# A change to a kernel

A Trainium2 kernel in Tile for eight cores. Each change is traced through the code before it is run; then its result is given, and at the end why.

## The inputs

From the reference program:

~~~python
kernel_name = 'mk_pixart_seq_d1_seqx_r8_355142'
~~~

The reference program's inputs, by name, type and shape, before any split over the cores:

~~~text
x: bfloat16 [32, 128, 128]
cond_1024: bfloat16 [32, 128]
ctx_1024: bfloat16 [32, 77, 128]
L0_xcond_W_mod: bfloat16 [128, 768]
L0_xcond_b_mod: bfloat16 [768]
L0_xcond_W_qkv: bfloat16 [128, 384]
L0_xcond_b_qkv: bfloat16 [384]
L0_xcond_W_proj: bfloat16 [128, 128]
L0_xcond_b_proj: bfloat16 [128]
L0_xcond_W_qc: bfloat16 [128, 128]
L0_xcond_b_qc: bfloat16 [128]
L0_xcond_W_kvc: bfloat16 [128, 256]
L0_xcond_b_kvc: bfloat16 [256]
L0_xcond_W_cproj: bfloat16 [128, 128]
L0_xcond_b_cproj: bfloat16 [128]
L0_xcond_W_mlp1: bfloat16 [128, 512]
L0_xcond_b_mlp1: bfloat16 [512]
L0_xcond_W_mlp2: bfloat16 [512, 128]
L0_xcond_b_mlp2: bfloat16 [128]
~~~

## The kernel

This version passes the check below.

~~~python
import numpy as np
import ml_dtypes
from concourse import mybir
from concourse.replica_groups import get_dma_mask_from_physical, logical_to_physical_core_id, CoreAddress
BF = mybir.dt.bfloat16
F32 = mybir.dt.float32
I32 = mybir.dt.int32
ALU = mybir.AluOpType
ACT = mybir.ActivationFunctionType
AX = mybir.AxisListType
ET = mybir.EngineType
B, N, H, S, NH, HD, MLP = 4, 128, 128, 77, 16, 8, 512
G = J = 4
EPS = 1e-6
SCALE = HD ** -0.5
SAFE = 1e24
def input_shard_spec():
    s = ("core_a", "core_b", "hbm")
    return {"x": (s, None, None), "cond_1024": (s, None), "ctx_1024": (s, None, None)}
LAT = {"pe": 200, "act": 200, "dve": 150, "pool": 90, "dma": 0}
BANKS = 8
class Op:
    __slots__ = ("alts", "fn", "deps", "succ", "banks", "fresh", "rank", "start", "end", "eng", "bias", "name")
class Bank:
    def __init__(self):
        self.left, self.phys = 0, None
class Plan:
    def __init__(self):
        self.ops, self.wr, self.rd, self.given = [], {}, {}, {}
    def bank(self):
        return Bank()
    def input(self, key, t):
        self.given[key] = t
    def add(self, alts, fn, r=(), w=(), banks=(), bias=0, name=""):
        o = Op()
        o.alts, o.fn, o.banks, o.bias, o.name = alts, fn, list(banks), bias, name
        o.deps, o.succ, o.start, o.fresh = set(), [], None, []
        t0 = 0
        for b in o.banks:
            if b.left == 0:
                o.fresh.append(b)
            b.left += 1
        for k in list(r):
            if k in self.wr:
                o.deps |= set(self.wr[k])
            else:
                t0 = max(t0, self.given[k])
            self.rd.setdefault(k, []).append(o)
        for k in list(w):
            o.deps |= set(self.rd.get(k, [])) | set(self.wr.get(k, []))
            self.wr[k], self.rd[k] = [o], []
        o.deps.discard(o)
        o.end = t0
        for d in o.deps:
            d.succ.append(o)
        self.ops.append(o)
        return o
    def solve(self):
        for o in reversed(self.ops):
            e, c = min(o.alts, key=lambda a: a[1])
            o.rank = c + o.bias + max((s.rank - s.bias + LAT[e] for s in o.succ), default=0) + 0
        free = {"pe": 0, "act": 0, "dve": 0, "pool": 0}
        last_tab = [None]
        bank_free = [0.0] * BANKS
        in_use = [False] * BANKS
        todo = [o for o in self.ops]
        left = {o: len(o.deps) for o in self.ops}
        ready = [o for o in self.ops if left[o] == 0]
        order = []
        while ready:
            best = None
            avail = sorted(bank_free[i] for i in range(BANKS) if not in_use[i])
            for o in ready:
                t = o.end
                if o.fresh:
                    if len(o.fresh) > len(avail):
                        continue
                    t = max(t, avail[len(o.fresh) - 1])
                for e, c in o.alts:
                    s = max([t, free[e]] + [d.start[1] + (LAT[d.eng] if d.eng != e or e != "pe" else 0) for d in o.deps])
                    key = (max(s, free[e]), -o.rank)
                    cand = (s, o, e, c)
                    if best is None:
                        best = {}
                    best.setdefault(o, []).append(cand)
            assert best, "no PSUM bank left"
            per = {}
            for o, cs in best.items():
                s, _, e, c = min(cs, key=lambda a: a[0] + a[3])
                per.setdefault(e, []).append((s, o, c))
            pick = None
            for e, lst in per.items():
                t0 = min(a[0] for a in lst)
                win = [a for a in lst if a[0] <= t0 + WINDOW[e]]
                a = max(win, key=lambda a: a[1].rank)
                if pick is None or a[0] < pick[0]:
                    pick = (a[0], a[1], e, a[2])
            s, o, e, c = pick
            for b in o.fresh:
                i = min((i for i in range(BANKS) if not in_use[i]), key=lambda i: bank_free[i])
                b.phys, in_use[i] = i, True
            o.start, o.eng = (s, s + c), e
            free[e] = s + c
            for b in o.banks:
                b.left -= 1
                if b.left == 0:
                    in_use[b.phys], bank_free[b.phys] = False, s + c + LAT[e]
            order.append(o)
            ready.remove(o)
            for n in o.succ:
                left[n] -= 1
                if left[n] == 0:
                    ready.append(n)
        assert len(order) == len(self.ops)
        return sorted(order, key=lambda o: o.start[0])
WINDOW = {"pe": 60, "act": 60, "dve": 40, "pool": 40}
class Direct:
    def __init__(self, run):
        self.run, self.n = run, 0
    def bank(self):
        b = Bank()
        b.phys, self.n = self.n % BANKS, self.n + 1
        return b
    def add(self, alts, fn, r=(), w=(), banks=(), bias=0, name=""):
        self.run(alts[0][0], fn, banks)
def kernel(tc, ins, outs):
    nc = tc.nc
    W = {k[len("L0_xcond_"):]: v for k, v in ins.items() if k.startswith("L0_xcond_")}
    cst_dram = nc.inline_tensor(np.eye(128, dtype=np.float32).astype(ml_dtypes.bfloat16), name="cst_table")
    with (
        tc.sbuf_pool(name="w", bufs=1) as wp,
        tc.psum_pool(name="ps", bufs=1) as ps,
    ):
        gath = wp.tile([128, 8, B, H], BF, name="gath")
        with tc.collective(replica_groups=[list(range(8))], shared_outs=[gath[:]], sems=B) as cc:
            body(tc, nc, outs[0], ins, W, cst_dram, wp, ps, gath, cc)
def dve_c(n, k=65):
    return n / 0.96 + k
def act_c(n, k=51):
    return n / 1.2 + k
def body(tc, nc, out, ins, W, cst_dram, wp, ps, gath, cc):
    pe, dve, act, pool = nc.tensor, nc.vector, nc.scalar, nc.gpsimd
    act.preload_act_table_set("natural_log_exp_and_others")
    E = {"pe": pe, "dve": dve, "act": act, "pool": pool}
    bank_tiles = [ps.tile([128, 512], F32, name=f"bank{i}") for i in range(BANKS)]
    def tl(shape, dt, name):
        return wp.tile(shape, dt, name=name)
    def mm(o, l, r, start=True, stop=True):
        pe.matmul(o, lhsT=l, rhs=r, start=start, stop=stop, skip_group_check=True)
    x = tl([128, B, H], BF, "x")
    cnd = tl([B, H], BF, "cnd")
    ctx = tl([S, B, H], BF, "ctx")
    cst = tl([128, 128], BF, "cst")
    wmod = tl([128, 6 * H], BF, "wmod")
    wqkv = tl([128, 3 * H], BF, "wqkv")
    wkvc = tl([128, 2 * H], BF, "wkvc")
    wproj = tl([128, H], BF, "wproj")
    wqc = tl([128, H], BF, "wqc")
    wcp = tl([128, H], BF, "wcp")
    w1 = tl([128, MLP], BF, "w1")
    w2 = tl([128, 4, H], BF, "w2")
    brow = {}
    e0 = tl([128, 128], BF, "e0")
    ones = tl([128, 128], BF, "ones")
    for k, n in (("b_mod", 768), ("b_qkv", 384), ("b_kvc", 256), ("b_proj", 128), ("b_qc", 128),
                 ("b_cproj", 128), ("b_mlp2", 128), ("b_mlp1", 512)):
        brow[k] = tl([128, n], BF, k)
        dve.memset(brow[k][:], 0.0)
        if k == "b_mod":
            dve.memset(e0[:], 0.0)
            dve.memset(e0[0:1, :], 1.0)
            dve.memset(ones[:], 1.0)
    epsc = tl([128, 1], F32, "epsc")
    dve.memset(epsc[:], EPS)
    mhalf = tl([128, 1], F32, "mhalf")
    dve.memset(mhalf[:], -0.5)
    def bsl(k, a=0, n=128):
        return brow[k][:, a:a + n]
    def bias_load(eng, k):
        eng.dma_start(out=brow[k][0:1, :], in_=W[k][:].unsqueeze(0))
    nc.sync.dma_start(out=x[:], in_=ins["x"].rearrange("b n h -> n b h"))
    act.dma_start(out=cnd[:], in_=ins["cond_1024"][:, :])
    act.dma_start(out=cst[:], in_=cst_dram[:, :])
    nc.sync.dma_start(out=wmod[:], in_=W["W_mod"][:, :])
    act.dma_start(out=wqkv[:], in_=W["W_qkv"][:, :])
    nc.sync.dma_start(out=ctx[:], in_=ins["ctx_1024"].rearrange("b s h -> s b h"))
    nc.sync.dma_start(out=wkvc[:], in_=W["W_kvc"][:, :])
    nc.sync.dma_start(out=wproj[:], in_=W["W_proj"][:, :])
    bias_load(pool, "b_mod")
    bias_load(pool, "b_qkv")
    bias_load(nc.sync, "b_kvc")
    bias_load(nc.sync, "b_proj")
    nc.sync.dma_start(out=wqc[:], in_=W["W_qc"][:, :])
    nc.sync.dma_start(out=wcp[:], in_=W["W_cproj"][:, :])
    bias_load(nc.sync, "b_qc")
    bias_load(nc.sync, "b_cproj")
    nc.sync.dma_start(out=w2[:], in_=W["W_mlp2"].rearrange("(c p) h -> p c h", p=128))
    bias_load(nc.sync, "b_mlp2")
    nc.sync.dma_start(out=w1[:], in_=W["W_mlp1"][:, :])
    bias_load(nc.sync, "b_mlp1")
    ident = cst[:, :]
    wkm_t = tl([128, J * 136], BF, "wkm")
    wkcm_t = tl([128, J * 136], BF, "wkcm")
    vp = tl([128, B, NH, HD + 1], BF, "vp")
    vcp = tl([S, B, NH, HD + 1], BF, "vcp")
    rows = tl([128, 2 * B + 1, H], BF, "rows")
    pool.memset(wkm_t[:], 0.0)
    pool.memset(wkcm_t[:], 0.0)
    pool.memset(vp[:], 1.0)
    pool.memset(vcp[:], 1.0)
    pool.memset(rows[:], 0.0)
    wkm = wkm_t[:, 0:512].rearrange("p (j c) -> p j c", j=J)
    wkcm = wkcm_t[:, 0:512].rearrange("p (j c) -> p j c", j=J)
    def masked_fill(t, src):
        dst = t[:].rearrange("p (j r) -> p j r", j=J)[:, :, 0:128].rearrange("p j (g r) -> p j g r", g=G)[:, :, :, 0:HD]
        return lambda e, _: E[e].tensor_copy(dst, src.rearrange("p (g j d) -> p j g d", g=G, j=J))
    ex = tl([128, B], F32, "ex")
    cT = tl([128, B], BF, "cT")
    cTr = tl([128, B, 128], BF, "cTr")
    mod = tl([128, 4, B], F32, "mod")
    xh = tl([128, B, H], BF, "xh")
    xnT = tl([128, B, N], BF, "xnT")
    qT = tl([128, B, N], BF, "qT")
    km = tl([128, B, J, N], BF, "km")
    ch = tl([S, B, H], BF, "ch")
    ctxT = tl([128, B, S], BF, "ctxT")
    kcm = tl([128, J, B, S], BF, "kcm")
    gates = tl([128, 2, B, H], BF, "gates")
    wpg = tl([128, B, H], BF, "wpg")
    w2g = tl([128, B, 4, H], BF, "w2g")
    vbs = tl([128, 2], BF, "vbs")
    pt = tl([128, 2, B, G, J * 128], BF, "pt")
    rec = tl([128, 2, B, NH], F32, "rec")
    okb = tl([128, 2, 2, B, NH], BF, "okb")
    on = tl([128, 2, B, NH, HD], BF, "on")
    oT = tl([128, 2, B, N], BF, "oT")
    x1 = tl([128, B, H], F32, "x1")
    x2 = tl([128, B, H], F32, "x2")
    xh2 = tl([128, 2, B, H], BF, "xh2")
    xt2 = tl([128, B, N], BF, "xt2")
    qc = tl([128, B, N], BF, "qc")
    xt3 = tl([128, B, N], BF, "xt3")
    hs = tl([128, B, 4, 128], BF, "hs")
    y = tl([128, B, H], BF, "y")
    st = tl([128, 4, B, 6], F32, "st")
    mv = tl([128, 4, B, 2], F32, "mv")
    rs = tl([128, 4, B], F32, "rs")
    ve = tl([128, 4, B], F32, "ve")
    flag = tl([1, 1], I32, "flag")
    ngm = tl([128, G, J], BF, "ngm")
    dg = tl([128, NH, 128], BF, "dg")
    def f32(bk, *shape):
        n = int(np.prod(shape))
        v = bank_tiles[bk.phys][:, 0:n]
        if len(shape) == 2:
            v = v.rearrange("p (a b) -> p a b", a=shape[0])
        return v
    def bf(bk, *shape):
        n = int(np.prod(shape))
        v = bank_tiles[bk.phys][:].bitcast(BF)[:, 0:n]
        if len(shape) == 2:
            v = v.rearrange("p (a b) -> p a b", a=shape[0])
        return v
    def copy(e, o, i):
        (act.copy if e == "act" else E[e].tensor_copy)(o, i)
    def flexc(n):
        return [("dve", dve_c(n)), ("act", act_c(n))]
    P128 = 75
    def lnorm_stats(p, i, b, src, key, P=128):
        p.add([("dve", 202)], lambda e, _: dve.bn_stats(out=st[0:P, i, b], in_=src), r=[key], w=[("st", i, b)], name=f"st{i}{b}")
        p.add([("dve", 75)], lambda e, _: dve.bn_aggr(out=mv[0:P, i, b], in_=st[0:P, i, b]), r=[("st", i, b)], w=[("mv", i, b)])
    def rstd_act(p, i, bs, P=128):
        a, b = bs[0], bs[-1] + 1
        def f(e, _):
            act.activation(ve[0:P, i, a:b], mv[0:P, i, a:b, 1], ACT.Ln, bias=epsc[0:P, :])
        p.add([("act", 190)], f, r=[("mv", i, k) for k in bs], w=[("ve", i, k) for k in bs])
        p.add([("act", 97)], lambda e, _: act.activation(rs[0:P, i, a:b], ve[0:P, i, a:b], ACT.Exp, scale=-0.5),
              r=[("ve", i, k) for k in bs], w=[("rs", i, k) for k in bs])
    def rstd_pool(p, i, b):
        p.add([("dve", 69)], lambda e, _: dve.tensor_scalar(out=ve[:, i, b:b + 1], in0=mv[:, i, b, 1:2], scalar1=EPS, scalar2=None, op0=ALU.add),
              r=[("mv", i, b)], w=[("ve", i, b)])
        p.add([("pool", 505)], lambda e, _: pool.tensor_tensor(out=rs[:, i, b:b + 1], in0=ve[:, i, b:b + 1], in1=mhalf[:], op=ALU.pow),
              r=[("ve", i, b)], w=[("rs", i, b)], name=f"pow{i}{b}")
    def normalize(p, alts, i, b, o, src, skey, okey, P=128):
        p.add(alts, lambda e, _: E[e].tensor_scalar(out=o, in0=src, scalar1=mv[0:P, i, b, 0:1], scalar2=rs[0:P, i, b:b + 1],
                                                    op0=ALU.subtract, op1=ALU.mult), r=[skey, ("mv", i, b), ("rs", i, b)], w=[okey],
              name=f"norm{i}{b}")
    def modulation(p):
        k = p.bank()
        p.add([("pe", 60)], lambda e, bk: pe.transpose(bf(bk[0], B), cnd[:], cst[0:B, 0:B]), r=["cnd", "cst"], w=["cps"], banks=[k])
        p.add([("act", 54)], lambda e, bk: act.activation(ex[:], bf(bk[0], B), ACT.Exp, scale=-1.0), r=["cps"], w=["ex"], banks=[k])
        p.add([("dve", 69)], lambda e, _: dve.tensor_scalar(out=ex[:], in0=ex[:], scalar1=1.0, scalar2=None, op0=ALU.add), r=["ex"], w=["ex2"])
        p.add([("dve", 85)], lambda e, _: dve.reciprocal(ex[:], ex[:]), r=["ex2"], w=["ex3"])
        p.add([("dve", 69)], lambda e, bk: dve.tensor_tensor(out=cT[:], in0=bf(bk[0], B), in1=ex[:], op=ALU.mult),
              r=["ex3", "cps"], w=["cT"], banks=[k])
        m = p.bank()
        def f(e, bk):
            mps = f32(bk[0], 4, B)
            for i, ch_ in enumerate((0, 1, 3, 4)):
                mm(mps[:, i], wmod[:, ch_ * H:(ch_ + 1) * H], cT[:], stop=False)
                if ch_ in (1, 4):
                    mm(mps[:, i], e0[:], ones[:, 0:B], start=False, stop=False)
                mm(mps[:, i], bsl("b_mod", ch_ * H), e0[:, 0:1].to_broadcast([128, B]), start=False)
        p.add([("pe", 300)], f, r=["cT", "wmod", "b_mod"], w=["mps"], banks=[m])
        p.add([("dve", 85)], lambda e, bk: dve.tensor_copy(mod[:], f32(bk[0], 4, B)), r=["mps"], w=["mod"], banks=[m], name="mod")
    def transpose_to(p, src, skey, okey, evac, alts, r=(), name=""):
        k = p.bank()
        p.add([("pe", P128)], lambda e, bk: pe.transpose(bf(bk[0], 128), src, ident), r=[skey, "cst"], w=[okey + ("ps",)], banks=[k],
              name="T" + name)
        p.add(alts, lambda e, bk: evac(e, bf(bk[0], 128)), r=[okey + ("ps",)] + list(r), w=[okey], banks=[k], name="tev" + name)
    def affine(e, o, i, s, t):
        if e == "act":
            act.activation(o, i, ACT.Identity, scale=s, bias=t)
        else:
            E[e].tensor_scalar(out=o, in0=i, scalar1=s, scalar2=t, op0=ALU.mult, op1=ALU.add)
    def front(p, b):
        normalize(p, [("dve", 223)], 0, b, xh[:, b], x[:, b], "x", ("xh", b))
        transpose_to(p, xh[:, b], ("xh", b), ("xnT", b), lambda e, i: affine(e, xnT[:, b], i, mod[:, 1, b:b + 1], mod[:, 0, b:b + 1]),
                     [("dve", 252), ("act", 343)], r=["mod"], name=f"x{b}")
        k = p.bank()
        def fk(e, bk):
            for j in range(J):
                mm(f32(bk[0], J, 128)[:, j], wkm[:, j], xnT[:, b])
        p.add([("pe", 4 * P128)], fk, r=[("xnT", b), "wkm"], w=[("kps", b)], banks=[k])
        p.add(flexc(512), lambda e, bk: copy(e, km[:, b], f32(bk[0], J, 128)), r=[("kps", b)], w=[("km", b)], banks=[k], name=f"km{b}")
        q = p.bank()
        def fq(e, bk):
            mm(f32(bk[0], 128), wqkv[:, 0:H], xnT[:, b], stop=False)
            mm(f32(bk[0], 128), bsl("b_qkv"), e0[:], start=False)
        p.add([("pe", 2 * P128)], fq, r=[("xnT", b), "wqkv", "b_qkv"], w=[("qps", b)], banks=[q])
        p.add(flexc(128), lambda e, bk: copy(e, qT[:, b], f32(bk[0], 128)), r=[("qps", b)], w=[("qT", b)], banks=[q], name=f"qT{b}")
    def front_v(p, b):
        v = p.bank()
        p.add([("pe", P128)], lambda e, bk: mm(f32(bk[0], 128), xnT[:, b], wqkv[:, 2 * H:3 * H]), r=[("xnT", b), "wqkv"], w=[("vps", b)], banks=[v])
        p.add(flexc(128), lambda e, bk: copy(e, vp[:, b, :, 0:HD], f32(bk[0], NH, HD)), r=[("vps", b)], w=[("vp", b)], banks=[v], name=f"vp{b}")
    def scores(p, i, b, q, keys, nk, rk, safe):
        ss = [p.bank() for _ in range(G)]
        for half in range(2):
            gs = (2 * half, 2 * half + 1)
            def f(e, bk, gs=gs):
                for j in range(J):
                    for n, g in enumerate(gs):
                        r = slice(32 * g, 32 * g + 32)
                        mm(f32(bk[n], 512)[0:nk, j * 128:(j + 1) * 128], keys(j)[r], q[r], start=j == 0, stop=j == J - 1)
            p.add([("pe", 4 * P128 + 160)], f, r=rk, w=[("S", i, b, g) for g in gs], banks=[ss[g] for g in gs], name=f"S{i}{b}{half}")
        if safe:
            for g in range(G):
                r = slice(32 * g, 32 * g + 32)
                k = p.bank()
                def f(e, bk, r=r, g=g):
                    fp = f32(bk[0], J, 128)
                    for j in range(J):
                        mm(fp[:, j, 0:nk], q[r], keys(j)[r])
                    dve.tensor_reduce(out=ngm[:, g], in_=fp[:, :, 0:nk], axis=AX.X, op=ALU.max, negate=True)
                p.add([("pe", 0)], f, banks=[k])
            def f(e, bk):
                dve.tensor_tensor(out=dg[:], in0=ident.unsqueeze(1).to_broadcast([128, NH, 128]),
                                  in1=ngm[:].rearrange("p g j -> p (g j)").unsqueeze(2).to_broadcast([128, NH, 128]), op=ALU.mult)
                for g in range(G):
                    mm(f32(bk[g], 512)[0:nk, :], ones[:, 0:nk], dg[:, 4 * g:4 * g + 4].rearrange("p j n -> p (j n)"), start=False)
            p.add([("dve", 0)], f, banks=ss)
        for g in range(G):
            p.add([("act", act_c(512))], lambda e, bk, g=g: act.activation(pt[0:nk, i, b, g], f32(bk[0], 512)[0:nk, :], ACT.Exp, scale=SCALE),
                  r=[("S", i, b, g)], w=[("pt", i, b, g)], banks=[ss[g]], name=f"exp{i}{b}{g}")
    def values(p, i, b, v, nk, vk, check):
        o = p.bank()
        for g in range(G):
            def f(e, bk, g=g):
                op = f32(bk[0], NH, HD + 1)
                for h in range(4 * g, 4 * g + 4):
                    mm(op[:, h], pt[0:nk, i, b, g, (h % 4) * 128:(h % 4 + 1) * 128], v[:, h])
            p.add([("pe", 110)], f, r=[("pt", i, b, g), vk], w=[("O", i, b, g)], banks=[o], name=f"PV{i}{b}{g}")
        ok = [("O", i, b, g) for g in range(G)]
        p.add([("dve", 165)], lambda e, bk: dve.reciprocal(rec[:, i, b], f32(bk[0], NH, HD + 1)[:, :, HD]), r=ok, w=[("rec", i, b)], banks=[o],
              name=f"rec{i}{b}")
        p.add([("dve", 202)], lambda e, bk: dve.tensor_tensor(out=on[:, i, b], in0=f32(bk[0], NH, HD + 1)[:, :, 0:HD],
                                                              in1=rec[:, i, b].unsqueeze(2).to_broadcast([128, NH, HD]), op=ALU.mult),
              r=ok + [("rec", i, b)], w=[("on", i, b)], banks=[o], name=f"on{i}{b}")
        if check:
            for s, (lim, cmp) in enumerate(((1 / SAFE, ALU.is_ge), (SAFE, ALU.is_le))):
                p.add([("pool", 130)], lambda e, _, s=s, lim=lim, cmp=cmp: pool.tensor_scalar(
                    out=okb[:, s, i, b], in0=rec[:, i, b], scalar1=lim, scalar2=None, op0=cmp), r=[("rec", i, b)], w=[("okb", s, i, b)])
        transpose_to(p, on[:, i, b].rearrange("p h d -> p (h d)"), ("on", i, b), ("oT", i, b), lambda e, t: copy(e, oT[:, i, b], t),
                     [("dve", 131), ("act", 158)], name=f"o{i}{b}")
    def residual(p, n, b, o, prev, pkey, pairs, bias, rk):
        k = p.bank()
        def f(e, bk):
            pp = f32(bk[0], 128)
            mm(pp, e0[:], bias, stop=False)
            for i, (l, w) in enumerate(pairs):
                mm(pp, l, w, start=False, stop=i == len(pairs) - 1)
        p.add([("pe", (len(pairs) + 1) * P128)], f, r=rk, w=[("rp", n, b)], banks=[k], name=f"proj{n}{b}")
        p.add([("dve", 202)], lambda e, bk: dve.tensor_tensor(out=o, in0=f32(bk[0], 128), in1=prev, op=ALU.add),
              r=[("rp", n, b), pkey], w=[("x", n, b)], banks=[k], name=f"add{n}{b}")
    def self_scores(p, b, safe=False):
        scores(p, 0, b, qT[:, b], lambda j: km[:, b, j], N, [("qT", b), ("km", b)], safe)
    def self_out(p, b, check=True):
        values(p, 0, b, vp[:, b], N, ("vp", b), check)
        residual(p, 1, b, x1[:, b], x[:, b], "x", [(oT[:, 0, b], wpg[:, b])], rows[:, b], [("oT", 0, b), "wpg", "rows_a"])
    def ln2(p, i, b, src, key):
        lnorm_stats(p, i, b, src, key)
        rstd_pool(p, i, b)
        normalize(p, [("dve", 256)], i, b, xh2[:, i - 2, b], src, key, ("xh2", i, b))
    def cross_scores(p, b, safe=False):
        ln2(p, 2, b, x1[:, b], ("x", 1, b))
        transpose_to(p, xh2[:, 0, b], ("xh2", 2, b), ("xt2", b), lambda e, t: copy(e, xt2[:, b], t), [("dve", 131), ("act", 158)], name=f"l2{b}")
        k = p.bank()
        def f(e, bk):
            mm(f32(bk[0], 128), bsl("b_qc"), e0[:], stop=False)
            mm(f32(bk[0], 128), wqc[:], xt2[:, b], start=False)
        p.add([("pe", 2 * P128)], f, r=[("xt2", b), "wqc", "b_qc"], w=[("qcp", b)], banks=[k])
        p.add(flexc(128), lambda e, bk: copy(e, qc[:, b], f32(bk[0], 128)), r=[("qcp", b)], w=[("qc", b)], banks=[k], name=f"qc{b}")
        scores(p, 1, b, qc[:, b], lambda j: kcm[:, j, b], S, [("qc", b), "kcm"], safe)
    def cross_out(p, b, check=True):
        values(p, 1, b, vcp[:, b], S, "vcp", check)
        residual(p, 2, b, x2[:, b], x1[:, b], ("x", 1, b), [(oT[:, 1, b], wcp[:])], rows[:, 2 * B], [("oT", 1, b), "wcp", "rows_c"])
    def mlp(p, b):
        ln2(p, 3, b, x2[:, b], ("x", 2, b))
        transpose_to(p, xh2[:, 1, b], ("xh2", 3, b), ("xt3", b), lambda e, t: affine(e, xt3[:, b], t, mod[:, 3, b:b + 1], mod[:, 2, b:b + 1]),
                     [("dve", 252), ("act", 343)], name=f"l3{b}")
        k = p.bank()
        def f(e, bk):
            for c in range(4):
                mm(f32(bk[0], 4, 128)[:, c], bsl("b_mlp1", c * 128), ones[:], stop=False)
                mm(f32(bk[0], 4, 128)[:, c], w1[:, c * 128:(c + 1) * 128], xt3[:, b], start=False)
        p.add([("pe", 8 * P128)], f, r=[("xt3", b), "w1", "b_mlp1"], w=[("hp", b)], banks=[k], name=f"mlp1{b}")
        first = p.ops and b == 0 if isinstance(p, Plan) else False
        exps = [("pt", 1, k, g) for k in range(B) for g in range(G)] if isinstance(p, Plan) else []
        p.add([("act", act_c(512) + (1300 if first else 0))],
              lambda e, bk: act.activation(hs[:, b].rearrange("p c n -> p (c n)"), f32(bk[0], 512), ACT.Gelu_apprx_tanh),
              r=[("hp", b)] + exps, w=[("hs", b)], banks=[k], name=f"gelu{b}")
        residual(p, 3, b, y[:, b], x2[:, b], ("x", 2, b), [(hs[:, b, c], w2g[:, b, c]) for c in range(4)], rows[:, B + b],
                 [("hs", b), ("w2g", b), "rows_m"])
    def context(p):
        for b in range(B):
            lnorm_stats(p, 1, b, ctx[:, b], "ctx", S)
        rstd_act(p, 1, list(range(B)), S)
        for b in range(B):
            normalize(p, [("pool", 770), ("dve", 223)], 1, b, ch[:, b], ctx[:, b], "ctx", ("ch", b), S)
        k = p.bank()
        def f(e, bk):
            for b in range(B):
                pe.transpose(bf(bk[0], B, 128)[:, b, 0:S], ch[:, b], cst[0:S, 0:S])
        p.add([("pe", 4 * P128)], f, r=[("ch", b) for b in range(B)] + ["cst"], w=["ctp"], banks=[k])
        p.add([("dve", 225), ("act", act_c(308))], lambda e, bk: copy(e, ctxT[:], bf(bk[0], B, 128)[:, :, 0:S]), r=["ctp"], w=["ctxT"], banks=[k])
        ctxTf = ctxT[:].rearrange("p b s -> p (b s)")
        for j in range(J):
            k = p.bank()
            p.add([("pe", 200)], lambda e, bk, j=j: mm(f32(bk[0], B * S), wkcm[:, j], ctxTf), r=["ctxT", "wkcm"], w=[("kcp", j)], banks=[k])
            p.add(flexc(B * S), lambda e, bk, j=j: copy(e, kcm[:, j].rearrange("p b s -> p (b s)"), f32(bk[0], B * S)),
                  r=[("kcp", j)], w=[("kcm", j)], banks=[k])
        p.wr["kcm"] = sum([p.wr[("kcm", j)] for j in range(J)], [])
        k = p.bank()
        def f(e, bk):
            for b in range(B):
                mm(f32(bk[0], B, H)[0:S, b], ctxT[:, b], wkvc[:, H:2 * H])
        p.add([("pe", 4 * P128)], f, r=["ctxT", "wkvc"], w=["vcps"], banks=[k])
        p.add(flexc(512), lambda e, bk: copy(e, vcp[:, :, :, 0:HD], f32(bk[0], 512)[0:S].rearrange("p (b h d) -> p b h d", b=B, h=NH)),
              r=["vcps"], w=["vcp"], banks=[k])
    def gate(p, i, ch_):
        k = p.bank()
        def f(e, bk):
            gp = f32(bk[0], B, H)
            for b in range(B):
                mm(gp[:, b], cTr[:, b], wmod[:, ch_ * H:(ch_ + 1) * H], stop=False)
                mm(gp[:, b], e0[:], bsl("b_mod", ch_ * H), start=False)
        p.add([("pe", 8 * P128)], f, r=["cTr", "wmod", "b_mod"], w=[("gp", i)], banks=[k])
        p.add(flexc(512), lambda e, bk: copy(e, gates[:, i].rearrange("p b h -> p (b h)"), f32(bk[0], 512)), r=[("gp", i)], w=[("gate", i)],
              banks=[k], name=f"gate{i}")
    def gates_(p):
        p.add([("pool", 550), ("dve", 335)], lambda e, _: E[e].tensor_copy(cTr[:], cT[:].unsqueeze(2).to_broadcast([128, B, 128])), r=["cT"], w=["cTr"])
        gate(p, 0, 2)
        p.add([("pool", 1107), ("dve", 335)], lambda e, _: E[e].tensor_tensor(
            out=wpg[:], in0=gates[:, 0], in1=wproj[:].unsqueeze(1).to_broadcast([128, B, H]), op=ALU.mult), r=[("gate", 0), "wproj"], w=["wpg"])
        k = p.bank()
        def f(e, bk):
            mm(f32(bk[0], 2)[:, 0:1], bsl("b_qkv", 2 * H), e0[:, 0:1])
            mm(f32(bk[0], 2)[:, 1:2], bsl("b_kvc", H), e0[:, 0:1])
        p.add([("pe", 60)], f, r=["b_qkv", "b_kvc"], w=["vb"], banks=[k])
        p.add([("dve", 67)], lambda e, bk: dve.tensor_copy(vbs[:], f32(bk[0], 2)), r=["vb"], w=["vbs"], banks=[k])
        r = p.bank()
        def f(e, bk):
            rp = f32(bk[0], 2, H)
            mm(rp[0:1, 0], vbs[:, 0:1], wproj[:], stop=False)
            mm(rp[0:1, 0], e0[:, 0:1], bsl("b_proj"), start=False)
            mm(rp[0:1, 1], vbs[:, 1:2], wcp[:], stop=False)
            mm(rp[0:1, 1], e0[:, 0:1], bsl("b_cproj"), start=False)
        p.add([("pe", 4 * P128)], f, r=["vbs", "wproj", "wcp", "b_proj", "b_cproj"], w=["rp"], banks=[r])
        p.add([("dve", 600)], lambda e, bk: dve.tensor_tensor(
            out=rows[0:1, 0:B], in0=gates[0:1, 0], in1=f32(bk[0], 2, H)[0:1, 0:1].to_broadcast([1, B, H]), op=ALU.mult),
            r=["rp", ("gate", 0)], w=["rows_a"], banks=[r])
        p.add(flexc(128), lambda e, bk: copy(e, rows[0:1, 2 * B], f32(bk[0], 2, H)[0:1, 1]), r=["rp"], w=["rows_c"], banks=[r])
        gate(p, 1, 5)
        for b in range(B):
            p.add([("pool", 1107), ("dve", 335)], lambda e, _, b=b: E[e].tensor_tensor(
                out=w2g[:, b], in0=w2[:], in1=gates[:, 1, b].unsqueeze(1).to_broadcast([128, 4, H]), op=ALU.mult),
                r=[("gate", 1), "w2"], w=[("w2g", b)])
        p.add([("pool", 1107), ("dve", 335)], lambda e, _: E[e].tensor_tensor(
            out=rows[0:1, B:2 * B], in0=gates[0:1, 1], in1=brow["b_mlp2"][0:1, :].unsqueeze(1).to_broadcast([1, B, H]), op=ALU.mult),
            r=[("gate", 1), "b_mlp2"], w=["rows_m"])
    p = Plan()
    for key, t in (("x", 2750), ("cnd", 2900), ("cst", 3100), ("wmod", 3700), ("wqkv", 4000), ("b_mod", 3800), ("b_qkv", 4300),
                   ("ctx", 4500), ("wkvc", 4800), ("wproj", 5100), ("b_kvc", 5500), ("b_proj", 5900), ("wqc", 6300), ("wcp", 6700),
                   ("b_qc", 7000), ("b_cproj", 7400), ("w2", 8200), ("b_mlp2", 8500), ("w1", 9000), ("b_mlp1", 9300)):
        p.input(key, t)
    p.add([("act", 1500)], lambda e, _: None)
    p.add([("dve", 1800)], lambda e, _: None)
    p.add([("pool", 4500)], lambda e, _: None)
    p.add([("pool", 230), ("dve", 300)], masked_fill(wkm_t, wqkv[:, H:2 * H]), r=["wqkv"], w=["wkm"])
    p.add([("pool", 230), ("dve", 300)], masked_fill(wkcm_t, wkvc[:, 0:H]), r=["wkvc"], w=["wkcm"])
    modulation(p)
    for b in range(B):
        lnorm_stats(p, 0, b, x[:, b], "x")
        rstd_act(p, 0, [b])
    for b in range(B):
        front(p, b)
        self_scores(p, b)
        front_v(p, b)
    gates_(p)
    context(p)
    for b in range(B):
        self_out(p, b)
    for b in range(B):
        cross_scores(p, b)
        cross_out(p, b)
    k = p.bank()
    p.add([("pe", 200)], lambda e, bk: mm(f32(bk[0], 256)[0:1, :], ones[:, 0:1], okb[:].rearrange("p s i b h -> p (s i b h)")),
          r=[("okb", s, i, b) for s in range(2) for i in range(2) for b in range(B)], w=["fps"], banks=[k])
    p.add([("dve", dve_c(256))], lambda e, bk: dve.tensor_reduce(out=flag[:], in_=f32(bk[0], 256)[0:1, :], axis=AX.X, op=ALU.min),
          r=["fps"], w=["flag"], banks=[k])
    for b in range(B):
        mlp(p, b)
    order = p.solve()
    with tc.manual_schedule():
        for o in order:
            o.fn(o.eng, o.banks)
    global LAST
    LAST = order
    nsafe = nc.values_load(flag[0:1, 0:1], engines=[ET.PE, ET.DVE, ET.Activation, ET.Pool], min_val=0, max_val=128)
    with tc.If(nsafe < 128):
        d = Direct(lambda e, fn, banks: fn(e, banks))
        for b in range(B):
            self_scores(d, b, True)
            self_out(d, b, False)
            cross_scores(d, b, True)
            cross_out(d, b, False)
            mlp(d, b)
    for b in range(B):
        nc.sync.dma_start(out=out[b], in_=y[:, b])
    for arm in tc.SwitchCoreId([ET.Pool, ET.SP], n=128):
        rk = arm.logical % 8
        if rk == 0:
            cc.wait_entry_barrier(synchronizes=[])
            for b in range(B):
                cc.wait_inc(cc.sems[b], 3 * 16 + 4 * 8, acquire=[gath[:, :, b]])
                nc.sync.dma_start(out=out.rearrange("(r b) n h -> b n r h", b=B)[b][:, 1:8], in_=gath[:, 1:8, b])
        else:
            tgt = logical_to_physical_core_id(arm.logical - rk, arm.node_id_4)
            for b in range(B):
                cc.remote_dma(gath[:, rk, b], y[:, b], remote_sem=cc.sems[b], pid=CoreAddress.from_physical(tgt).pnc,
                              routing_id=arm.pa.rid, dma_engine_mask=get_dma_mask_from_physical(arm.pa.phys, tgt))
~~~

## The check

Each version is built for the chip and then run in the instruction-level simulator with its race detector on. The run must end, and the outputs must be finite and agree with the reference within bounds. A version can fail by a data race, a semaphore race, a deadlock, NaN or inf, wrong values, a read of memory that it has not written, or a refusal by the build. The simulator fills memory that was never written with NaN and refuses most reads of bytes that still belong to an earlier tile. Tile gives a tile its slot at its first write; tiles of one tag take their slots in the order in which the code first writes them, while other ready work may be reordered; a deadlock over slots is found when the kernel is built.

## Change 1, to the kernel above

~~~diff
--- before.py
+++ after.py
@@ -27,7 +27,7 @@
 class Plan:
     def __init__(self):
         self.ops, self.wr, self.rd, self.given = [], {}, {}, {}
-    def bank(self):
+    def bank(self, score=False):
         return Bank()
     def input(self, key, t):
         self.given[key] = t
@@ -39,6 +39,9 @@
         for b in o.banks:
             if b.left == 0:
                 o.fresh.append(b)
+                b.first = o
+            else:
+                o.deps.add(b.first)
             b.left += 1
         for k in list(r):
             if k in self.wr:
@@ -115,11 +118,12 @@
         return sorted(order, key=lambda o: o.start[0])
 WINDOW = {"pe": 60, "act": 60, "dve": 40, "pool": 40}
 class Direct:
-    def __init__(self, run):
-        self.run, self.n = run, 0
-    def bank(self):
-        b = Bank()
-        b.phys, self.n = self.n % BANKS, self.n + 1
+    def __init__(self, run, banks):
+        self.run, self.banks, self.n = run, banks, [0, 0]
+    def bank(self, score=False):
+        b, pool = Bank(), self.banks[:4] if score else self.banks[4:]
+        b.phys = pool[self.n[score] % len(pool)]
+        self.n[score] += 1
         return b
     def add(self, alts, fn, r=(), w=(), banks=(), bias=0, name=""):
         self.run(alts[0][0], fn, banks)
@@ -131,7 +135,7 @@
         tc.sbuf_pool(name="w", bufs=1) as wp,
         tc.psum_pool(name="ps", bufs=1) as ps,
     ):
-        gath = wp.tile([128, 8, B, H], BF, name="gath")
+        gath = wp.tile([128, 8, 4 * H], BF, name="gath")
         with tc.collective(replica_groups=[list(range(8))], shared_outs=[gath[:]], sems=B) as cc:
             body(tc, nc, outs[0], ins, W, cst_dram, wp, ps, gath, cc)
 def dve_c(n, k=65):
@@ -178,11 +182,15 @@
         return brow[k][:, a:a + n]
     def bias_load(eng, k):
         eng.dma_start(out=brow[k][0:1, :], in_=W[k][:].unsqueeze(0))
-    nc.sync.dma_start(out=x[:], in_=ins["x"].rearrange("b n h -> n b h"))
+    xs = [ins["x"][b].rearrange("(p q) h -> q p h", q=4) for b in range(B)]
+    nc.sync.dma_start(out=x[:, 0], in_=xs[0])
     act.dma_start(out=cnd[:], in_=ins["cond_1024"][:, :])
+    nc.sync.dma_start(out=wmod[:], in_=W["W_mod"][:, :])
     act.dma_start(out=cst[:], in_=cst_dram[:, :])
-    nc.sync.dma_start(out=wmod[:], in_=W["W_mod"][:, :])
+    nc.sync.dma_start(out=x[:, 1], in_=xs[1])
     act.dma_start(out=wqkv[:], in_=W["W_qkv"][:, :])
+    nc.sync.dma_start(out=x[:, 2], in_=xs[2])
+    act.dma_start(out=x[:, 3], in_=xs[3])
     nc.sync.dma_start(out=ctx[:], in_=ins["ctx_1024"].rearrange("b s h -> s b h"))
     nc.sync.dma_start(out=wkvc[:], in_=W["W_kvc"][:, :])
     nc.sync.dma_start(out=wproj[:], in_=W["W_proj"][:, :])
@@ -231,7 +239,7 @@
     vbs = tl([128, 2], BF, "vbs")
     pt = tl([128, 2, B, G, J * 128], BF, "pt")
     rec = tl([128, 2, B, NH], F32, "rec")
-    okb = tl([128, 2, 2, B, NH], BF, "okb")
+    okb = tl([128, B, 2, 2, NH], BF, "okb")
     on = tl([128, 2, B, NH, HD], BF, "on")
     oT = tl([128, 2, B, N], BF, "oT")
     x1 = tl([128, B, H], F32, "x1")
@@ -246,7 +254,7 @@
     mv = tl([128, 4, B, 2], F32, "mv")
     rs = tl([128, 4, B], F32, "rs")
     ve = tl([128, 4, B], F32, "ve")
-    flag = tl([1, 1], I32, "flag")
+    flag = [tl([1, 1], I32, f"flag{i}") for i in range(2)]
     ngm = tl([128, G, J], BF, "ngm")
     dg = tl([128, NH, 128], BF, "dg")
     def f32(bk, *shape):
@@ -314,7 +322,7 @@
         else:
             E[e].tensor_scalar(out=o, in0=i, scalar1=s, scalar2=t, op0=ALU.mult, op1=ALU.add)
     def front(p, b):
-        normalize(p, [("dve", 223)], 0, b, xh[:, b], x[:, b], "x", ("xh", b))
+        normalize(p, [("dve", 223)], 0, b, xh[:, b], x[:, b], ("x", 0, b), ("xh", b))
         transpose_to(p, xh[:, b], ("xh", b), ("xnT", b), lambda e, i: affine(e, xnT[:, b], i, mod[:, 1, b:b + 1], mod[:, 0, b:b + 1]),
                      [("dve", 252), ("act", 343)], r=["mod"], name=f"x{b}")
         k = p.bank()
@@ -334,7 +342,7 @@
         p.add([("pe", P128)], lambda e, bk: mm(f32(bk[0], 128), xnT[:, b], wqkv[:, 2 * H:3 * H]), r=[("xnT", b), "wqkv"], w=[("vps", b)], banks=[v])
         p.add(flexc(128), lambda e, bk: copy(e, vp[:, b, :, 0:HD], f32(bk[0], NH, HD)), r=[("vps", b)], w=[("vp", b)], banks=[v], name=f"vp{b}")
     def scores(p, i, b, q, keys, nk, rk, safe):
-        ss = [p.bank() for _ in range(G)]
+        ss = [p.bank(True) for _ in range(G)]
         for half in range(2):
             gs = (2 * half, 2 * half + 1)
             def f(e, bk, gs=gs):
@@ -379,7 +387,7 @@
         if check:
             for s, (lim, cmp) in enumerate(((1 / SAFE, ALU.is_ge), (SAFE, ALU.is_le))):
                 p.add([("pool", 130)], lambda e, _, s=s, lim=lim, cmp=cmp: pool.tensor_scalar(
-                    out=okb[:, s, i, b], in0=rec[:, i, b], scalar1=lim, scalar2=None, op0=cmp), r=[("rec", i, b)], w=[("okb", s, i, b)])
+                    out=okb[:, b, s, i], in0=rec[:, i, b], scalar1=lim, scalar2=None, op0=cmp), r=[("rec", i, b)], w=[("okb", s, i, b)])
         transpose_to(p, on[:, i, b].rearrange("p h d -> p (h d)"), ("on", i, b), ("oT", i, b), lambda e, t: copy(e, oT[:, i, b], t),
                      [("dve", 131), ("act", 158)], name=f"o{i}{b}")
     def residual(p, n, b, o, prev, pkey, pairs, bias, rk):
@@ -396,7 +404,7 @@
         scores(p, 0, b, qT[:, b], lambda j: km[:, b, j], N, [("qT", b), ("km", b)], safe)
     def self_out(p, b, check=True):
         values(p, 0, b, vp[:, b], N, ("vp", b), check)
-        residual(p, 1, b, x1[:, b], x[:, b], "x", [(oT[:, 0, b], wpg[:, b])], rows[:, b], [("oT", 0, b), "wpg", "rows_a"])
+        residual(p, 1, b, x1[:, b], x[:, b], ("x", 0, b), [(oT[:, 0, b], wpg[:, b])], rows[:, b], [("oT", 0, b), "wpg", "rows_a"])
     def ln2(p, i, b, src, key):
         lnorm_stats(p, i, b, src, key)
         rstd_pool(p, i, b)
@@ -499,8 +507,8 @@
             out=rows[0:1, B:2 * B], in0=gates[0:1, 1], in1=brow["b_mlp2"][0:1, :].unsqueeze(1).to_broadcast([1, B, H]), op=ALU.mult),
             r=[("gate", 1), "b_mlp2"], w=["rows_m"])
     p = Plan()
-    for key, t in (("x", 2750), ("cnd", 2900), ("cst", 3100), ("wmod", 3700), ("wqkv", 4000), ("b_mod", 3800), ("b_qkv", 4300),
-                   ("ctx", 4500), ("wkvc", 4800), ("wproj", 5100), ("b_kvc", 5500), ("b_proj", 5900), ("wqc", 6300), ("wcp", 6700),
+    for key, t in ((("x", 0, 0), 2400), ("cnd", 2650), ("wmod", 3400), ("cst", 3700), (("x", 0, 1), 3950), ("wqkv", 4300), (("x", 0, 2), 4500),
+                   (("x", 0, 3), 4800), ("b_mod", 4000), ("b_qkv", 4900), ("ctx", 5200), ("wkvc", 5400), ("wproj", 5100), ("b_kvc", 5500), ("b_proj", 5900), ("wqc", 6300), ("wcp", 6700),
                    ("b_qc", 7000), ("b_cproj", 7400), ("w2", 8200), ("b_mlp2", 8500), ("w1", 9000), ("b_mlp1", 9300)):
         p.input(key, t)
     p.add([("act", 1500)], lambda e, _: None)
@@ -510,7 +518,7 @@
     p.add([("pool", 230), ("dve", 300)], masked_fill(wkcm_t, wkvc[:, 0:H]), r=["wkvc"], w=["wkcm"])
     modulation(p)
     for b in range(B):
-        lnorm_stats(p, 0, b, x[:, b], "x")
+        lnorm_stats(p, 0, b, x[:, b], ("x", 0, b))
         rstd_act(p, 0, [b])
     for b in range(B):
         front(p, b)
@@ -523,39 +531,56 @@
     for b in range(B):
         cross_scores(p, b)
         cross_out(p, b)
-    k = p.bank()
-    p.add([("pe", 200)], lambda e, bk: mm(f32(bk[0], 256)[0:1, :], ones[:, 0:1], okb[:].rearrange("p s i b h -> p (s i b h)")),
-          r=[("okb", s, i, b) for s in range(2) for i in range(2) for b in range(B)], w=["fps"], banks=[k])
-    p.add([("dve", dve_c(256))], lambda e, bk: dve.tensor_reduce(out=flag[:], in_=f32(bk[0], 256)[0:1, :], axis=AX.X, op=ALU.min),
-          r=["fps"], w=["flag"], banks=[k])
+    for i, bs in enumerate((range(B - 1), range(B - 1, B))):
+        k, n = p.bank(), len(bs) * 4 * NH
+        p.add([("pe", 200)], lambda e, bk, bs=bs, n=n: mm(f32(bk[0], n)[0:1, :], ones[:, 0:1],
+                                                          okb[:, bs[0]:bs[-1] + 1].rearrange("p b s i h -> p (b s i h)")),
+              r=[("okb", s, i_, b) for s in range(2) for i_ in range(2) for b in bs], w=[("fps", i)], banks=[k])
+        p.add([("dve", dve_c(n))], lambda e, bk, i=i, n=n: dve.tensor_reduce(out=flag[i][:], in_=f32(bk[0], n)[0:1, :], axis=AX.X, op=ALU.min),
+              r=[("fps", i)], w=[("flag", i)], banks=[k])
     for b in range(B):
         mlp(p, b)
     order = p.solve()
-    with tc.manual_schedule():
-        for o in order:
-            o.fn(o.eng, o.banks)
-    global LAST
-    LAST = order
-    nsafe = nc.values_load(flag[0:1, 0:1], engines=[ET.PE, ET.DVE, ET.Activation, ET.Pool], min_val=0, max_val=128)
-    with tc.If(nsafe < 128):
-        d = Direct(lambda e, fn, banks: fn(e, banks))
-        for b in range(B):
-            self_scores(d, b, True)
-            self_out(d, b, False)
-            cross_scores(d, b, True)
-            cross_out(d, b, False)
-            mlp(d, b)
-    for b in range(B):
-        nc.sync.dma_start(out=out[b], in_=y[:, b])
-    for arm in tc.SwitchCoreId([ET.Pool, ET.SP], n=128):
-        rk = arm.logical % 8
-        if rk == 0:
-            cc.wait_entry_barrier(synchronizes=[])
-            for b in range(B):
-                cc.wait_inc(cc.sems[b], 3 * 16 + 4 * 8, acquire=[gath[:, :, b]])
-                nc.sync.dma_start(out=out.rearrange("(r b) n h -> b n r h", b=B)[b][:, 1:8], in_=gath[:, 1:8, b])
-        else:
-            tgt = logical_to_physical_core_id(arm.logical - rk, arm.node_id_4)
-            for b in range(B):
-                cc.remote_dma(gath[:, rk, b], y[:, b], remote_sem=cc.sems[b], pid=CoreAddress.from_physical(tgt).pnc,
-                              routing_id=arm.pa.rid, dma_engine_mask=get_dma_mask_from_physical(arm.pa.phys, tgt))
+    cut = max(i for i, o in enumerate(order) if o.name in [f"add3{b}" for b in range(B - 1)]) + 1
+    def redo(i, bs, banks):
+        nsafe = nc.values_load(flag[i][0:1, 0:1], engines=[ET.PE, ET.DVE, ET.Activation, ET.Pool], min_val=0, max_val=128)
+        with tc.If(nsafe < 128, preferred_fallthrough_block=False):
+            d = Direct(lambda e, fn, bk: fn(e, bk), banks)
+            for b in bs:
+                self_scores(d, b, True)
+                self_out(d, b, False)
+                cross_scores(d, b, True)
+                cross_out(d, b, False)
+                mlp(d, b)
+    def ship(bs):
+        with tc.manual_schedule(engines={ET.SP}):
+            for b in bs:
+                nc.sync.dma_start(out=out[b].rearrange("(p q) f -> q p f", q=4), in_=y[:, b])
+            for arm in tc.SwitchCoreId([ET.Pool, ET.SP], n=128):
+                rk = arm.logical % 8
+                if rk == 0:
+                    if bs[0] == 0:
+                        cc.wait_entry_barrier(synchronizes=[])
+                    for b in bs:
+                        part = gath[32 * b:32 * b + 32]
+                        cc.wait_inc(cc.sems[b], 4 * (3 * 16 + 4 * 8), acquire=[part])
+                        nc.sync.dma_start(out=out.rearrange("(r b) n h -> b r (n h)", b=B)[b].rearrange("r (p m) -> p r m", p=32)[:, 1:8],
+                                          in_=part[:, 1:8])
+                else:
+                    tgt = logical_to_physical_core_id(arm.logical - rk, arm.node_id_4)
+                    for b in bs:
+                        for q in range(4):
+                            cc.remote_dma(gath[32 * b:32 * b + 32, rk, q * H:(q + 1) * H], y[32 * q:32 * q + 32, b],
+                                          remote_sem=cc.sems[b], pid=CoreAddress.from_physical(tgt).pnc,
+                                          routing_id=arm.pa.rid, dma_engine_mask=get_dma_mask_from_physical(arm.pa.phys, tgt))
+    def trace(ops):
+        with tc.manual_schedule():
+            for o in ops:
+                o.fn(o.eng, o.banks)
+    trace(order[:cut])
+    live = {b.phys for b in {b for o in order[:cut] for b in o.banks} & {b for o in order[cut:] for b in o.banks}}
+    redo(0, range(B - 1), [i for i in range(BANKS) if i not in live])
+    ship(range(B - 1))
+    trace(order[cut:])
+    redo(1, range(B - 1, B), list(range(BANKS)))
+    ship(range(B - 1, B))
~~~

### Trace

1. Hunks in order.
 - `Plan.bank(score=False)`; `Plan.add` records `b.first` and makes later ops on a bank depend on it.
 - `Direct` takes a bank list: `[:4]` for scores, `[4:]` for the rest.
 - `gath` becomes [128, 8, 512].
 - `x` arrives in four DMAs with tokens permuted; `wmod` moves in the sync queue.
 - `okb` becomes [128, B, 2, 2, NH]; `flag` becomes two tiles.
 - Keys `"x"` become `("x", 0, b)`; the estimated arrival times change.
 - The check matmul and reduce split into batches 0..2 and batch 3.
 - The tail is cut in two: `trace`, `redo`, `ship`, each run twice, with semaphore target `4 * (3 * 16 + 4 * 8)`.

2. Can the new `b.first` edge make a cycle or a missing attribute? `b.left` is 0 only on the first add of a bank, since every add increments it and only `solve` decrements. So `b.first` exists before any `else`. The edge points from an earlier op to a later one, hence no cycle. For `values`, PV g=1..3 now follow PV g=0, the op listed in `fresh`. `o.deps.discard(o)` follows and `succ` is built from the set. Legal.

3. Can the planner run out of banks? Score ops take two banks, whose only consumers are the exps, and exps need no fresh bank. A PV bank is opened by PV g=0, which waits for the exp of its own g=0 scores and for its value tile (`vk`). At most four self and a few cross PV banks can be open, and their consumers need none. Nothing printed fills all eight with holders that need a ninth; this is not a proof over every order.

4. Key renames. `lnorm_stats`, `normalize` in `front`, and `self_out` all use `("x", 0, b)`, and the input list gives (0,0), (0,1), (0,2), (0,3). `residual` writes `("x", n, b)` with n of 1, 2, 3, so there is no collision. Every other key (`cnd`, `wmod`, `cst`, `ctx`, `wkvc`) is still given. These times only shape the order; actual waits come from the tiles touched.

5. Token permutation. `"(p q) h -> q p h"` with q=4 puts token 4p+q at partition 32q+p. For p=0, q=1, token 1 lands at partition 32; token 127 (p=31, q=3) lands at 127. Self-attention treats keys and queries as a set, cross-attention and MLP act per token, so the permutation passes through unchanged. The local store uses the same pattern on `out[b]`, which undoes it.

6. Shape question: source [4, 32, 128] against `x[:, 0]` [128, 128]. Element counts match, 16384 each, and the walk order matches: q outer, p, h. The SBUF side keeps its partitions in dim 0 alone, which is the placement the Trainium skill's SBUF page requires; the blocked form is on the DRAM side. Whether the builder demands equal ranks is not printed. The merged `(q p)` form would not be one stride (1 token times q, 4 tokens times p), so a 3-D form is the natural one. This remains the main unseen point at the build.

7. `gath`. A sender writes `gath[32b:32b+32, rk, q*H:(q+1)*H]` from `y[32q:32q+32, b]`: [32,128] each. So gath[32b+p, rk, q*128+h] is token 4p+q. The root stores to `"r (p m) -> p r m"` with p=32, m = 16384/32 = 512: element m = q*128+h of block p is token 4p+q. Shapes are [32, 7, 512] on both sides. For b=0, q=0: partitions 0..31, columns 0..127; for b=3, q=3: partitions 96..127, columns 384..511. All within bounds and disjoint.

8. Semaphore count. Before, seven senders gave 3*16 + 4*8 = 80 per batch with one DMA each. Now each gives four DMAs on the same `cc.sems[b]`, hence 320. Does a 32-partition copy still post the full count? Likely: the engine masks come from the same call as before. The wait is for the total of all 28 DMAs, so no intermediate value matters. No other increment goes to that semaphore, and each batch has its own.

9. Split check. `okb[:, b, s, i]` is written [128, 16] per op. Slice 0:3 has 3*2*2*16 = 192 columns, slice 3:4 has 64; n = 3*64 and 64 agree. The reads list all s, i_ and b of `bs`. Lambdas bind `bs`, `n`, `i` by default arguments. Each sum over 128 partitions reaches 128 when all are good, as the `nsafe < 128` test wants.

10. Is `flag[0]` written in `order[:cut]`? `add3{b}` has no dependency on it, so the cut does not force it. Trace by time: `gelu0` carries every cross-attention exp key, batch 3 included, and its cost has 1300 added; each gelu costs 512/1.2 + 51, about 478. The last of add3 for batches 0..2 therefore starts over 2000 ns after the last exp. The okb ops of batch 2 need only `rec(1,2)`, earlier work, plus 130 each on pool. The check matmul has a low rank, but PE has idle gaps while the gelus wait, and selection uses a window of 60. So it should land well before the cut; this rests on the plan's numbers, not on an edge. `flag[1]` is read only after both traces.

11. `redo(0)` banks. `live` holds physical banks of Bank objects used on both sides of the cut. After the last add3 of 0..2, what remains is likely batch 3's tail: its transpose bank, its MLP bank and its residual bank, taken one after another, and perhaps a check bank. That leaves five or more, so `banks[4:]` is not empty and `% len(pool)` is safe. The bank live across the branch is not overwritten. A fresh bank in the tail may be one redo used, which is finished by then under tracked dependences.

12. With a short rest pool, does a direct-mode bank hold two things? `o` is last read by the `on` multiply before `transpose_to` takes the next bank; even one bank would only serialise. In the safe path each row tile's matmuls into `k` are followed by the vector reduce, so a later row tile in the same bank waits for that reader. Score banks are four, one per g.

13. Does redo(0) disturb the tail? It rewrites slices of batches 0..2; the tail belongs to batch 3. `ngm` and `dg` are used in redo only. `gelu3`'s function table across the branch is placed by the builder.

14. `ship` twice. The root's first ship waits for the entry barrier once, then for batches 0..2 from senders, none of which waits on the root beyond that barrier. The second waits for batch 3. Senders' `y[:, 3]` is written after the first ship reads only `y[:, 0:3]`. DRAM rows are distinct: root stores `out` rows b, gathered rows r≥1. No wait cycle appears.

15. Weighing. No fault follows from the printed lines. The riskiest accesses are the load of `flag[0]`, closed by the exp keys in `gelu` with its 1300 cost, and the 3-D DRAM pattern against a 2-D tile, which rests on matching element counts. The keywords `engines={ET.SP}` and `preferred_fallthrough_block` are unseen. The forecast is a pass, with a build refusal or an early flag read as the residual risks.

Verdict before the run: it passes the check (chance of passing: 73 in 100).

### Result

The version passed the check.

## Why change 1 passed

A near version produced NaN or inf:

~~~text
concourse.bass_interp.WorkerFailure: Worker process crashed during simulation: 1 (exit code 1), 2 (exit code 1), 3 (exit code 1), 4 (exit code 1), 5 (exit code 1), 6 (exit code 1), 7 (exit code 1), 8 (exit code 1)
Worker 1 raised bass_rust.NonfiniteError: dt.float32@bank4_109_set:[[512, 128], [1, 512]]_acted has 2322 nonfinite elements, 3.5430908203125%
(The other workers' errors are in this exception's `raised`, and on stderr.)
~~~

From that version to this one:

~~~diff
--- before.py
+++ after.py
@@ -40,4 +40,7 @@
             if b.left == 0:
                 o.fresh.append(b)
+                b.first = o
+            else:
+                o.deps.add(b.first)
             b.left += 1
         for k in list(r):
~~~

The riskiest place is bank allocation in `solve`. The four PV ops of `values` share one bank but write different keys `("O", i, b, g)`, so no key orders them. Only the first one added carries the bank in `fresh`. `if len(o.fresh) > len(avail): continue` holds back that op alone; a sibling with an empty `fresh` passes. Placed first, it is traced into whichever `b.phys` the opener receives later, a bank that may still hold another op's data at that point. `o.deps.add(b.first)` makes every later user of a bank follow its opener, hence the allocation. The code itself sets this rule.

The near version lacks only `b.first = o` and that `else`. Its message names an activation over all 512 columns of `bank4` on 128 partitions, with 2322 of 65536 results nonfinite. Likely PV sums overwrote self-attention scores, and `ACT.Exp` of the large sums overflowed; cross scores span only 77 partitions. The message does not name the overwriting op. The kernel before the change also lacked the edge; likely its planned times put each opener first (its order is not printed).

On a chip. No chip run of this version is shown, and a pass in the simulator leaves that open.

The trace in hindsight. The forecast was right. Step 2 decided it: "PV g=1..3 now follow PV g=0, the op listed in `fresh`". It tested for a cycle or a missing attribute, and did not say that without the edge a sibling could overwrite a live bank. Steps 3, 10 and 11 rested on the unprinted order, step 6 on an unseen shape check, step 8 on unseen engine masks, and step 15 on unseen keywords. The pass settles in the simulator that the 3-D source, the keywords, the 320 count and the `flag[0]` order hold. A run through `redo` is not shown.

To carry over. When a planner assigns a shared PSUM bank at its first-listed user, check that every other user depends on that op, above all after a change of planned times; users with separate keys are otherwise free to come first.
